# A change to a kernel

A Trainium2 kernel in raw Bass. Each change is traced through the code before it is run; then its result is given, and at the end why.

## The inputs

From the reference program:

~~~python
kernel_name = 'mk_conv_attn_hybrid_d2_conv_nchw256_r2_6672eb'
~~~

The reference program's inputs, by name, type and shape:

~~~text
x: float32 [8, 128, 32, 32]
L0_conv_Wq: float32 [64, 128]
L0_conv_bq: float32 [64]
L0_conv_Wk: float32 [64, 128]
L0_conv_bk: float32 [64]
L0_conv_Wv: float32 [64, 128]
L0_conv_bv: float32 [64]
L0_conv_Wo: float32 [128, 64]
L0_conv_bo: float32 [128]
L1_attn_W_in: float32 [584, 128]
L1_attn_conv_w: float32 [320, 4]
L1_attn_conv_b: float32 [320]
L1_attn_dt_bias: float32 [8]
L1_attn_A_log: float32 [8]
L1_attn_Dp: float32 [8]
L1_attn_gnorm_w: float32 [256]
L1_attn_norm_w: float32 [128]
L1_attn_W_out: float32 [128, 256]
L1_ffn_router_w: float32 [8, 128]
L1_ffn_w1: float32 [8, 128, 128]
L1_ffn_b1: float32 [8, 128]
L1_ffn_w2: float32 [8, 128, 128]
L1_ffn_b2: float32 [8, 128]
~~~

## The kernel

This version passes the check below. Parts that the changes do not touch are left out, as marked.

~~~python
from contextlib import ExitStack
import concourse.bass as bass
from concourse import mybir
ALU = mybir.AluOpType
ACT = mybir.ActivationFunctionType
F32 = mybir.dt.float32
F32R = mybir.dt.float32r
AX_X = mybir.AxisListType.X
AX_XY = mybir.AxisListType.XY
P = 128
BANK = 512
def hybrid_kernel(nc, x, x_tok, wqk, bqk, wv, bv_rows, wo2, bo, ident, fold, group_mean,
# ... lines 13 to 15 left out
    B, C, N = x.shape
# ... lines 17 to 23 left out
    NH = dt_bias.shape[1]
    HD = DI // NH
    DS = 32
    DCONV = conv_w.shape[2]
# ... lines 28 to 33 left out
    with ExitStack() as ctx:
        def sb(name, shape, dt=F32):
            return ctx.enter_context(nc.sbuf_tensor(name, shape, dt))
        def sem(name):
            return ctx.enter_context(nc.semaphore(name))
        ps = ctx.enter_context(nc.psum_tensor("ps", [P, 8, BANK], F32))
        b_qk = sb("b_qk", [P, 1])
        id_f = sb("id_f", [P, P])
        neg_half = sb("neg_half", [P, 2 * NT])
        neg_one = sb("neg_one", [P, NT])
        X = sb("X", [P, B, N])
        bst = sb("bst", [P, NT, 6])
        bmv = sb("bmv", [P, NT, 2])
        bve = sb("bve", [P, 2, NT])
        nmean = sb("nmean", [P, NT])
        rs = sb("rs", [P, B, 2, NT])
        rp1 = sb("rp1", [P, B, NT])
        rnb = sb("rnb", [P, B, 2, NT])
        gst = sb("gst", [P, B, 2, 6])
        gmv = sb("gmv", [P, B, 2])
        gE = sb("gE", [P, B, 2])
        gm = sb("gm", [P, B, 2])
        gvar = sb("gvar", [P, B])
        grs = sb("grs", [P, B])
        w_zh = sb("w_zh", [P, DI + NH], F32R)
# ... lines 59 to 64 stand in the diff
        w_dt = sb("w_dt", [P, 2, NH], F32R)
        dtb = sb("dtb", [P, NH])
        a_neg = sb("a_neg", [P, NH])
        d_col = sb("d_col", [P, 2])
        d_diag = sb("d_diag", [P, 2, P])
        id_mean = sb("id_mean", [P, P])
        decf = sb("decf", [P, 2, DS, NT - 1])
        y_w = sb("y_w", [P, 2, 5, P])
        w_out = y_w[:, :, 4, :]
        g_w = sb("g_w", [P, 2])
        tri_f = sb("tri_f", [P, P])
        ones_f = sb("ones_f", [P, P])
        lhs_c = [sb(f"lhs_c{u}", [P, NT, P], F32R) for u in range(2)]
        rhs_c = [sb(f"rhs_c{u}", [P, NH, P], F32R) for u in range(2)]
# ... lines 79 to 84 left out
        q_a, q_b, k_a = [asb("q_a0", [P, N], F32R)], [asb("q_b0", [P, N], F32R)], [asb("k_a0", [P, N], F32R)]
        xn = asb("xn", [P, N])
        v_f = [asb("v_f0", [P, NT, DV])]
        pt = asb("pt", [P, NT, N])
        q_a.append(asb("q_a1", [P, N], F32R))
        q_b.append(asb("q_b1", [P, N], F32R))
        k_a.append(asb("k_a1", [P, N], F32R))
        v_f.append(asb("v_f1", [P, NT, DV]))
        probs = asb("probs", [P, 2, N])
        xc = asb("xc", [P, B, N])
# ... lines 95 to 97 left out
        o_t = asb("o_t", [P, N])
# ... lines 99 to 111 left out
        xh = msb("xh", [P, N], F32R)
        xl = msb("xl", [P, N], F32R)
        cacc_2 = msb("cacc2", [P, 3, N])
        c_rep = msb("c_rep", [P, N])
# ... lines 116 to 147 left out
        cacc = [msb("cacc0", [P, 3, N]), cacc_1, cacc_2]
# ... lines 149 to 264 left out
        m_tap_ready = sem("m_tap_ready")
        m_conv_ready = sem("m_conv_ready")
        m_silu_ready = sem("m_silu_ready")
        m_dt_ready = sem("m_dt_ready")
        m_exponent_ready = sem("m_exponent_ready")
        m_cumulated = sem("m_cumulated")
        m_rows_ready = sem("m_rows_ready")
        m_x_turned = sem("m_x_turned")
        m_x_gathered = sem("m_x_gathered")
        m_inner_product = sem("m_inner_product")
        m_inner_ready = sem("m_inner_ready")
        m_rows_read = sem("m_rows_read")
        m_row_factors_ready = sem("m_row_factors_ready")
        m_row_factors_written = sem("m_row_factors_written")
        m_row_factors_spread = sem("m_row_factors_spread")
        m_c_spread = sem("m_c_spread")
# ... lines 281 to 307 left out
        lo_banks, hi_banks = ps[:, 0:2, :], ps[:, 2:4, :]
        cum_dram = nc.dram_tensor("cum_dram", (2, 2, NT * NH, P), F32, kind="Internal").ap()
        exp_dram = nc.dram_tensor("exp_dram", (2, NT * NH, P), F32, kind="Internal").ap()
# ... lines 311 to 325 left out
        def group_banks(b, g):
            return ((O, hi_banks, lo_banks), (O, lo_banks, hi_banks), (hi_banks, lo_banks, hi_banks))[min(b, 2)][g]
# ... lines 328 to 337 left out
        def _(sp):
            def load_pictures(b0, b1):
                for b in range(b0, b1):
                    sp.dma_start(xc[:, b, :], x[b]).then_inc(picture_loaded, 16)
                    if b == 0:
                        for dst, src in loads[:9]:
                            sp.dma_start(dst[:], src).then_inc(attn_weights_loaded, 16)
                    sp.wait_ge(picture_loaded, 16 * (b + 1))
            def spread(b, u, first, last):
# ... lines 347 to 350 left out
                if first:
                    load_pictures(4, B)
                    for dst, src in loads[9:]:
                        sp.dma_start(dst[:], src).then_inc(mamba_weights_loaded, 16)
# ... lines 355 to 358 left out
            def decay_rows(b, u, first, last):
                sp.wait_ge(m_rows_ready, b + 1)
                sp.sem_inc(wait_carrier, 1)
                if not first:
                    sp.wait_ge(m_decay_product, NT * (b - 1) + 1)
                    sp.sem_inc(wait_carrier, 1)
                for part, src in ((0, cth), (1, ctl)):
                    sp.dma_start(cum_dram[u, part], src[:].bitcast(F32)).then_inc(m_rows_written, 16)
                sp.wait_ge(m_rows_written, 32 * (b + 1))
                for part in range(2):
                    rows = cum_dram[u, part].rearrange("(c h) t -> c h t", h=NH)
                    sp.dma_start(rhs_c[u][NT * part:NT * part + NT].bitcast(F32), rows).then_inc(m_rows_read, 16)
                    rows = cum_dram[u, part].rearrange("(c h) t -> h c t", h=NH)
                    r0 = 2 * NT + NH * part
                    sp.dma_start(lhs_c[u][r0:r0 + NH].bitcast(F32), rows).then_inc(m_rows_read, 16)
# ... lines 374 to 376 left out
                if b >= 2:
                    sp.wait_ge(m_y_product, NT * (b - 1))
                    sp.sem_inc(wait_carrier, 1)
                for h in range(4):
                    rows = exp_dram[u].rearrange("(o k h) t -> h o k t", o=1, h=4)[h].to_broadcast([DS, 2 * NT, P])
                    dst = c_dec[u][h * DS:(h + 1) * DS].rearrange("p c g t -> p (c g) t")
                    sp.dma_start(dst, rows).then_inc(m_row_factors_spread, 16)
                sp.wait_ge(m_silu_ready, 3 * b + 3)
                sp.sem_inc(wait_carrier, 1)
                if b > 0:
                    sp.wait_ge(m_c_decayed, 2 * b)
                    sp.sem_inc(wait_carrier, 1)
# ... lines 389 to 395 stand in the diff
                sp.sem_inc(wait_carrier, 1)
            scanned(sp, decay_rows)
            sp.wait_ge(m_inner_ready, B)
            sp.sem_inc(out_free, 2)
            for dst, src in expert_loads:
                sp.dma_start(dst[:], src).then_inc(e_weights_loaded, 16)
            for b in range(B):
# ... lines 403 to 405 left out
                sp.sem_inc(out_free, 1)
        @block.gpsimd
        def _(pool):
# ... lines 409 to 416 left out
            for b in range(B):
                if b == 0:
                    pool.wait_ge(tokens_loaded[0], 16 * 2)
                elif b == 2:
                    pool.wait_ge(tokens_loaded[1], 16 * (B - 2))
                xb = X[:, b, :].rearrange("p (t c) -> p t c", c=P)
                nc.gpsimd.tensor_tensor(xb, xb, b_o[:].rearrange("p (o c) -> p o c", o=1).to_broadcast([P, NT, P]),
                                        ALU.add).then_inc(x_biased, 1)
# ... lines 425 to 428 left out
            def norms(b):
# ... lines 430 to 433 left out
                nc.gpsimd.tensor_tensor(rp1[:, b], rs[:, b, 0, :], ones_f[:, 0:NT], ALU.add)
                nc.gpsimd.tensor_tensor(rnb[:, b], rs[:, b], nmean[:].rearrange("p (o t) -> p o t", o=1).to_broadcast([P, 2, NT]),
                                        ALU.mult).then_inc(m_scales_ready, 1)
            def operand(b, u, c):
# ... lines 438 to 441 left out
                nc.gpsimd.tensor_tensor(heads(xdt[c % 2][:]), heads(xs[u][:, c, :]), per_head(dts[b % 3][:, c, :]),
                                        ALU.mult).then_inc(m_xdt_ready, 1)
            def totals(b, u):
                pool.wait_ge(m_row_factors_spread, 64 * (b + 1))
                pool.sem_inc(wait_carrier, 1)
                if not isinstance(b, int) or b > 0:
                    pool.wait_ge(m_state_ready, b)
                    pool.sem_inc(wait_carrier, 1)
                for g in range(2):
                    totals = c_dec[u][:, 1:NT - 1, g, P - 1].rearrange("p (o c) -> p o c", o=1)
                    nc.gpsimd.tensor_copy(decf[:, g, :, 1:NT - 1],
# ... lines 453 to 459 stand in the diff
            def weighted(b, u, part):
                pool.wait_ge(m_wend_ready, b + 1)
                pool.wait_ge(m_x_gathered, 3 * b + 2)
                if not isinstance(b, int) or b > 0:
                    pool.wait_ge(m_increments_product, b)
                c0, c1 = ((0, 4), (4, NT - 1))[part]
                nc.gpsimd.tensor_tensor(
# ... lines 467 to 469 left out
                    ALU.mult).then_inc(m_xw_ready, 1)
# ... lines 471 to 479 left out
            def pieces(b, slot):
                for part, of, at in pool_parts:
                    if slot_of(b, at) == slot and b + 1 < B:
                        part(b + 1, (b + 1) % 2, *of)
# ... lines 484 to 499 left out
            def norm(b, u):
# ... lines 501 to 503 left out
                nc.gpsimd.tensor_tensor(enb[:], ers[:], emv[:, :, 0], ALU.mult).then_inc(e_shift_ready, 1)
                pool.wait_ge(e_shift_ready, 2 * b + 1)
                nc.gpsimd.tensor_tensor(enb[:], enb[:], neg_one[:], ALU.mult).then_inc(e_shift_ready, 1)
            def start_sum(b, u):
# ... lines 508 to 510 left out
                nc.gpsimd.tensor_tensor(acc[u][:].rearrange("p t c -> p (t c)"), X[:, b, :],
                                        un[:].rearrange("p t c -> p (t c)"), ALU.add).then_inc(e_sum_started, 1)
# ... lines 513 to 529 left out
        def _(pe):
# ... lines 531 to 590 left out
            def out_projection(b):
                pe.wait_ge(o_normed, b + 1)
                pe.sem_inc(wait_carrier, 1)
# ... lines 594 to 620 left out
            def attend(b, u, first, last):
                for j in range(NT):
# ... lines 623 to 634 left out
                    if j == 5 and last:
                        group(0, 0, 0, 0)
                        group(0, 0, 0, 1)
# ... lines 638 to 640 left out
            def cols(banks, t, w):
                q = BANK // w
                return banks[:, t // q, (t % q) * w:(t % q + 1) * w]
            def split(o, lhs, rhs):
                nc.tensor.matmul(o, lhs[0], rhs[0], start=True, stop=False)
                nc.tensor.matmul(o, lhs[0], rhs[1], start=False, stop=False)
                return nc.tensor.matmul(o, lhs[1], rhs[0], start=False, stop=True)
            def group(b, u, g, h):
                if h == 0:
                    if g == 0:
# ... lines 651 to 653 left out
                        elif b > 1:
                            pe.wait_ge(m_inner_ready, b)
                    elif g == 1:
                        if b == 1:
                            pe.wait_ge(m_x_gathered, 3)
                        elif b > 1:
                            pe.wait_ge(m_dt_copied, b + 1)
                            pe.wait_ge(m_x_gathered, 3 * b)
                    elif b == 0:
                        pe.wait_ge(m_dt_copied, 1)
                    elif b == 1:
                        pe.wait_ge(m_inner_ready, 1)
# ... lines 666 to 673 stand in the diff
                pe.wait_ge(m_normed, b + 1)
                if b == 1:
                    pe.wait_ge(m_z_ready, 2)
                elif b > 1:
                    pe.wait_ge(m_x_gathered, 3 * b - 2)
                for t in range(NT):
                    last = nc.tensor.transpose(cols(normed_banks(b), t, P), xt[:, t, :], id_f[:])
                last.then_inc(m_normed_turned, 1)
            def steps(b, u):
                pe.wait_ge(m_xl_ready, b + 1)
                for t in range(NT):
                    r = slice(t * P, (t + 1) * P)
                    o = step_banks(b)[:, 0, 2 * t * NH:2 * (t + 1) * NH]
                    nc.tensor.matmul(o, xh[:, r], w_dt[:].rearrange("p k h -> p (k h)"), start=True, stop=False)
                    last = nc.tensor.matmul(o, xl[:, r], w_dt[:].rearrange("p k h -> p (k h)"), start=False, stop=True)
                last.then_inc(m_z_product, 1)
            def gates(b, u, k, h):
# ... lines 691 to 698 left out
                r = slice(h * BANK, (h + 1) * BANK)
                c = slice(g * P, (g + 1) * P)
                last = split(gate_banks(b, g)[:, h, :], (w_zh[:, c], w_zl[:, c]), (xh[:, r], xl[:, r]))
                if h == 1:
                    last.then_inc(m_z_product, 1)
            def turn_x(b, u, g):
                pe.wait_ge(m_silu_ready, 3 * b + g + 1)
# ... lines 706 to 708 left out
                for t in range(NT):
                    last = nc.tensor.transpose(cols((lo_banks, hi_banks)[g], t, P), cacc[b % 3][:, g, t * P:(t + 1) * P], id_f[:])
                last.then_inc(m_x_turned, 1)
            def cumulate(b, u):
# ... lines 713 to 720 left out
            def turn_b(b, u):
                pe.wait_ge(m_silu_ready, 3 * b + 3)
                if 0 < b < B - 1:
                    pe.wait_ge(m_xl_ready, b + 2)
                else:
# ... lines 726 to 741 stand in the diff
                if c == 0:
                    pe.wait_ge(m_rows_read, 64 * (b + 1))
                if n == 0:
                    pe.wait_ge(m_dt_copied, 2)
# ... lines 746 to 752 left out
            def increments(b, u):
                pe.wait_ge(m_x_gathered, 3 * b + 3)
                o = ps[:, 7, 0:2 * DS * (NT - 1)].rearrange("p (g d c) -> p g d c", g=2, c=NT - 1)
                for c in range(NT - 1):
                    if c % 4 == 0:
                        pe.wait_ge(m_xw_ready, 2 * b + 1 + c // 4)
                    for h in range(NH):
                        r = slice(h % 4 * DS, h % 4 * DS + DS)
                        last = nc.tensor.matmul(o[r, h // 4, :, c], b_tok[u][:, c, :], xw[:, c, h * HD:(h + 1) * HD],
                                                start=True, stop=True, tile_position=(0, h % 4 * DS),
                                                skip_group_check=True)
                last.then_inc(m_increments_product, 1)
            def output_rows(b, u, c):
                o = ps[:, 6 + c % 2, 0:DI].rearrange("p (g t) -> p g t", g=2)
                t = slice(c * P, (c + 1) * P)
# ... lines 768 to 771 left out
                for g in range(2):
                    nc.tensor.matmul(o[:, g, :], d_diag[:, g, :], cacc[b % 3][:, g, t], start=(g == 0), stop=False,
                                     skip_group_check=True)
                if c >= 1:
                    for h in range(NH):
                        r = slice(h % 4 * DS, h % 4 * DS + DS)
# ... lines 778 to 794 left out
            def scan(b, u, first, last):
                for c in range(NT):
# ... lines 797 to 799 left out
                    if n == 1:
                        cumulate(1, 1)
# ... lines 802 to 818 left out
                    elif c == 3:
                        pe.wait_ge(m_x_gathered, 3 * B)
                        turn_tokens(0)
                    elif c == 4:
# ... lines 823 to 825 left out
                    elif c == 6:
                        turn_weights(0, 0)
                    elif c == 7:
                        second_biases(0)
# ... lines 830 to 836 stand in the diff
                        part(b + ahead, (b + ahead) % 2, *of)
            Y_BANKS = [(3, 6, 7)[n % 3] for n in range(2 * NE - 1)] + [6]
            def expert(b, u, n):
                e, h = n // 2, n % 2
# ... lines 841 to 843 left out
                r = slice(h * BANK, (h + 1) * BANK)
                split(ps[:, 4 + n % 2, :], (w1_h[:, e, :], w1_l[:, e, :]),
                      (uh[u][:, r], ul[u][:, r])).then_inc(e_hidden_product, 1)
            def second(b, n, first):
# ... lines 848 to 852 left out
                elif not first:
# ... lines 854 to 858 left out
            def turn_tokens(b):
# ... lines 860 to 862 left out
                elif b == 1:
                    pe.wait_ge(e_bias_added, 1)
                for t in range(NT):
                    last = nc.tensor.transpose(cols(lo_banks, t, P), un[:, t, :], id_f[:])
# ... lines 867 to 877 left out
            def turn_weights(b, u):
                pe.wait_ge(e_gates_ready, b + 1)
                pe.sem_inc(wait_carrier, 1)
                nc.tensor.transpose(ps[:, 2, P:2 * P], comb_s[u][:].rearrange("p k t e -> p (k t e)"),
                                    id_f[:]).then_inc(e_gates_turned, 1)
# ... lines 883 to 961 left out
        def _(act):
            def q_high(b, u):
                act.wait_ge(qk_product, b + 1)
                nc.scalar.activation(q_a[u][0:DK].rearrange("p (a n) -> p a n", a=2), O[0:DK],
                                     ACT.Identity, bias=b_qk[0:DK, 0:1]).then_inc(qk_high_ready, 1)
            def k_high(b, u):
                nc.scalar.activation(k_a[u][0:DK].rearrange("p (a n) -> p a n", a=2), O[DK:2 * DK],
                                     ACT.Identity, bias=b_qk[DK:2 * DK, 0:1]).then_inc(qk_high_ready, 1)
            def exponentials(b, u, j, start=False):
# ... lines 971 to 973 left out
                nc.scalar.activation(probs[:, j % 2, :].rearrange("p (a n) -> p a n", a=2), S[j % 2], ACT.Exp,
                                     bias=nmax[:, j:j + 1], accum_out=rsum[u][:, j:j + 1]).then_inc(probs_ready, 1)
# ... lines 976 to 1015 left out
            def two(t):
                return t.rearrange("p (a n) -> p a n", a=2)
            def normed(b, u):
# ... lines 1019 to 1021 left out
                for t in range(NT):
                    last = nc.scalar.activation(xt[:, t, :], X[:, b, t * P:(t + 1) * P], ACT.Identity,
                                                bias=rnb[:, b, 1, t:t + 1], scale=rs[:, b, 1, t:t + 1])
                last.then_inc(m_normed, 1)
            def shortcut(b, u):
                act.wait_ge(m_normed, b + 1)
                for t in range(NT):
                    xb = X[:, b, t * P:(t + 1) * P]
                    last = nc.scalar.activation(xb, xb, ACT.Identity, bias=rnb[:, b, 0, t:t + 1],
                                                scale=rp1[:, b, t:t + 1])
                last.then_inc(m_residual_ready, 1)
            def high(b, u):
                act.wait_ge(m_normed_turned, b + 1)
                nc.scalar.activation(two(xh[:]), normed_banks(b), ACT.Copy).then_inc(m_xh_ready, 1)
# ... lines 1036 to 1042 stand in the diff
                nc.scalar.activation(dtp[:].rearrange("p t k h -> p (t k h)"), step_banks(b)[:, 0, 0:2 * NT * NH],
                                     ACT.Copy).then_inc(m_dt_copied, 1)
            def silus(b, u):
                for g in range(2):
# ... lines 1047 to 1053 stand in the diff
                nc.scalar.preload_act_table_set("natural_log_exp_and_others")
            def softplus(b, u):
                act.wait_ge(m_exponent_ready, 2 * b + 1)
                nc.scalar.activation(dte[:], dta[:], ACT.Exp, scale=-1.0).then_inc(m_softplus_step, 1)
                act.wait_ge(m_softplus_step, 2 * b + 1)
                nc.scalar.activation(dtl[:], dte[:], ACT.Ln, bias=1.0).then_inc(m_softplus_step, 1)
            def gather_x(b, u):
                for g in range(2):
                    act.wait_ge(m_x_turned, 3 * b + g + 1)
                    nc.scalar.activation(xs[u][:, :, g * P:(g + 1) * P].rearrange("p (a t) c -> p a t c", a=2),
                                         (lo_banks, hi_banks)[g].rearrange("p a (t c) -> p a t c", c=P),
# ... lines 1065 to 1073 left out
            def gather_b(b, u):
                act.wait_ge(m_x_turned, 3 * b + 3)
                nc.scalar.activation(b_tok[u][:].rearrange("p t s -> p (t s)"), lo_banks[:, 1, 0:NT * DS],
# ... lines 1077 to 1107 left out
            def token_norm(b):
# ... lines 1109 to 1112 left out
                for t in range(NT):
                    last = nc.scalar.activation(un[:, t, :], X[:, b, t * P:(t + 1) * P], ACT.Identity,
                                                bias=enb[:, t:t + 1], scale=ers[:, t:t + 1])
                last.then_inc(e_normed, 1)
            def token_high(b, u):
                act.wait_ge(e_turned, b + 1)
                nc.scalar.activation(two(uh[u][:]), lo_banks, ACT.Copy).then_inc(e_high_ready, 1)
# ... lines 1120 to 1122 left out
            def gelu(b, n):
# ... lines 1124 to 1126 left out
                nc.scalar.activation(hid[n % 2][:], ps[:, 4 + n % 2, :], ACT.Gelu,
                                     bias=b1_f[:, n // 2:n // 2 + 1]).then_inc(e_hidden_ready, 1)
            def store(b, u):
                act.wait_ge(e_sum_turned, b + 1)
                act.wait_ge(out_free, b + 1)
                nc.scalar.activation(two(o_ch[u][:]), lo_banks, ACT.Copy).then_inc(e_out_ready, 1)
# ... lines 1133 to 1180 left out
        def _(dve):
# ... lines 1182 to 1188 left out
            own = [0]
            def link(ins):
                own[0] += 1
                ins.then_inc(dve_linked, 1)
                dve.wait_ge(dve_linked, own[0])
            def moments(n):
                b = slice(*stat_groups[n])
                nc.vector.tensor_copy(gE[:, b, 0], gmv[:, b, 0])
                link(nc.vector.tensor_tensor(gE[:, b, 1], gmv[:, b, 0], gmv[:, b, 0], ALU.mult))
                nc.vector.tensor_tensor(gE[:, b, 1], gE[:, b, 1], gmv[:, b, 1], ALU.add).then_inc(moments_ready, 1)
            def variances(n):
                b = slice(*stat_groups[n])
# ... lines 1201 to 1203 left out
                link(nc.vector.tensor_tensor(gvar[:, b], gm[:, b, 0], gm[:, b, 0], ALU.mult))
                link(nc.vector.tensor_tensor(gvar[:, b], gm[:, b, 1], gvar[:, b], ALU.subtract))
                nc.vector.tensor_scalar(gvar[:, b], gvar[:, b], 0.0, GN_EPS, ALU.max, ALU.add).then_inc(var_ready, 1)
            def scale_weights():
                dve.wait_ge(mamba_weights_loaded, 16 * (len(loads) - 9 + 2))
                nc.vector.tensor_scalar(w_z[:], w_z[:], n_w[:, 0:1], None, ALU.mult)
                link(nc.vector.tensor_scalar(w_x[:], w_x[:], n_w[:, 0:1], None, ALU.mult))
            def scale_outputs():
                for g in range(2):
                    nc.vector.tensor_scalar(y_w[:, g, 4, :], y_w[:, g, 4, :], g_w[:, g:g + 1], None, ALU.mult)
                    nc.vector.tensor_scalar(d_diag[:, g, :], id_f[:], d_col[:, g:g + 1], None, ALU.mult)
                nc.vector.tensor_scalar(id_mean[:], id_f[:], 1.0 / DI, None, ALU.mult)
            def high_weights():
                nc.vector.tensor_copy(w_zh[:], w_z[:])
                link(nc.vector.tensor_copy(w_xh[:], w_x[:]))
            def decay_operands(u, side):
                dst = (lhs_c, rhs_c)[side][u]
                nc.vector.tensor_copy(dst[:].rearrange("p c t -> p (c t)"), cst_f[:, side, :])
            def low_weights():
# ... lines 1223 to 1228 stand in the diff
                link(nc.vector.tensor_scalar(a_neg[:], a_neg[:], -1.0, None, ALU.mult))
            preparations = {(2, 6.5): (scale_weights, ()), (3, 0.5): (scale_outputs, ()), (3, 6.5): (high_weights, ()),
                            (4, 0.5): (decay_operands, (0, 0)), (4, 6.5): (decay_operands, (0, 1)),
                            (5, 0.5): (decay_operands, (1, 0)), (5, 6.5): (decay_operands, (1, 1)),
                            (6, 0.5): (low_weights, ()), (6, 6.5): (small_weights, ())}
            def normalize(b, n):
                dve.wait_ge(rstd_ready, n + 1)
                nc.vector.tensor_scalar(xn[:].rearrange("p (r c) -> p r c", r=R),
                                        xc[:, b, :].rearrange("p (c r) -> p r c", r=R), gm[:, b, 0:1],
                                        grs[:, bass.ds(b, 1)], ALU.subtract, ALU.mult).then_inc(xn_ready, 1)
            def q_low(b, u):
                dve.wait_ge(qk_high_ready, 2 * b + 1)
                nc.vector.scalar_tensor_tensor(q_a[u][DK:2 * DK].rearrange("p (a n) -> p a n", a=2), O[0:DK],
                                               b_qk[0:DK, 0:1],
                                               q_a[u][0:DK].bitcast(F32).rearrange("p (a n) -> p a n", a=2),
                                               ALU.add, ALU.subtract).then_inc(qk_low_ready, 1)
            def k_low(b, u):
                dve.wait_ge(qk_high_ready, 2 * b + 2)
                nc.vector.scalar_tensor_tensor(k_a[u][DK:2 * DK].rearrange("p (a n) -> p a n", a=2), O[DK:2 * DK],
                                               b_qk[DK:2 * DK, 0:1],
                                               k_a[u][0:DK].bitcast(F32).rearrange("p (a n) -> p a n", a=2),
                                               ALU.add, ALU.subtract).then_inc(qk_low_ready, 1)
            def v_parts(b, u):
                dve.wait_ge(v_product, b + 1)
                v_bias = b_v[:].rearrange("p (o v) -> p o v", o=1).to_broadcast([P, NT, DV])
                nc.vector.tensor_tensor(v_f[u][:], O[:, 0, :].rearrange("p (k v) -> p k v", v=DV), v_bias,
                                        ALU.add).then_inc(v_ready, 1)
# ... lines 1256 to 1262 left out
            def divide(b, u):
# ... lines 1264 to 1267 left out
                nc.vector.tensor_tensor(o_n[:], O[:, 0, :].rearrange("p (k v) -> p k v", v=DV),
                                        rinv[:].rearrange("p (k o) -> p k o", o=1).to_broadcast([P, NT, DV]),
                                        ALU.mult).then_inc(o_normed, 1)
            def residual(b):
# ... lines 1272 to 1274 left out
                nc.vector.tensor_tensor(xb, O, xb, ALU.add).then_inc(x_updated, 1)
            def moments_step(b, ins, k):
                ins.then_inc(m_moments_step, 1)
                dve.wait_ge(m_moments_step, 3 * b + k)
            def token_statistics(b):
                dve.wait_ge(x_updated, b + 1)
                dve.sem_inc(wait_carrier, 1)
# ... lines 1282 to 1284 left out
            def token_moments(b):
                dve.sem_inc(wait_carrier, 1)
# ... lines 1287 to 1293 left out
                nc.vector.scalar_tensor_tensor(bve[:, 1, :], bve[:, 0, :], F32_EPS, bmv[:, :, 1],
                                               ALU.mult, ALU.add).then_inc(m_var_ready, 1)
            divide_at, residual_at, statistics_at, moments_at = 1.5, 2.5, 5.5, 7
            normalize_at, q_low_at, k_low_at, v_at = 1.5, 4, 4.5, 6
            def beside(b, u, first, last, slot):
# ... lines 1299 to 1307 left out
                if (b, slot) in preparations:
                    part, of = preparations[b, slot]
# ... lines 1310 to 1319 left out
            def attend(b, u, first, last):
                for j in range(NT):
# ... lines 1322 to 1329 left out
                    if j == 0 and first:
                        statistics(1).then_inc(dve_linked, 1)
                        own[0] += 1
                        dve.wait_ge(dve_linked, own[0])
# ... lines 1334 to 1346 left out
                    if last and j >= 5:
                        fronts[0]["conv"](0, j - 4)
            def two(t):
                return t.rearrange("p (a n) -> p a n", a=2)
# ... lines 1351 to 1354 left out
            def tile(t, banks=lo_banks):
                return banks[:, t // 4, (t % 4) * P:(t % 4 + 1) * P]
            def front(b, u):
# ... lines 1358 to 1360 left out
                def step(ins):
                    n[0] += 1
                    ins.then_inc(m_dve_step, 1)
                    dve.wait_ge(m_dve_step, DVE_FRONT_STEPS * b + n[0])
                def low():
                    dve.wait_ge(m_xh_ready, b + 1)
# ... lines 1367 to 1379 stand in the diff
                        ins.then_inc(m_conv_ready, 1)
                def steps():
                    dve.wait_ge(m_dt_copied, b + 1)
                    step(nc.vector.tensor_tensor(dtr[:], dtp[:, :, 0, :], dtp[:, :, 1, :], ALU.add))
                    step(nc.vector.tensor_tensor(dtr[:], dtr[:],
                                                 dtb[:].rearrange("p (o h) -> p o h", o=1).to_broadcast([P, NT, NH]),
                                                 ALU.add))
                    nc.vector.scalar_tensor_tensor(dta[:], xf, -1.0, xf, ALU.mult,
                                                   ALU.max).then_inc(m_exponent_ready, 1)
                def softplus(half):
                    if half == 0:
                        dve.wait_ge(m_softplus_step, 2 * b + 2)
                        step(nc.vector.tensor_scalar(dtw[:], dte[:], 1.0, None, ALU.add))
                        nc.vector.reciprocal(dti[:], dtw[:])
                        step(nc.vector.tensor_scalar(dtc[:], dtw[:], -1.0, None, ALU.add))
                        step(nc.vector.tensor_tensor(dtc[:], dte[:], dtc[:], ALU.subtract))
                    else:
                        step(nc.vector.tensor_tensor(dtc[:], dtc[:], dti[:], ALU.mult))
                        step(nc.vector.tensor_tensor(dtl[:], dtl[:], dtc[:], ALU.add))
                        step(nc.vector.scalar_tensor_tensor(df, xf, 0.0, dtl[:], ALU.max, ALU.add))
                        nc.vector.tensor_tensor(dec_a[:].rearrange("p (c h) -> p c h", h=NH), dts[b % 3][:],
                                                a_neg[:].rearrange("p (o h) -> p o h", o=1).to_broadcast([P, NT, NH]),
                                                ALU.mult).then_inc(m_dt_ready, 1)
                def exponents():
# ... lines 1404 to 1413 left out
                def ends():
                    dve.wait_ge(m_factors_ready, b + 1)
                    nc.vector.tensor_tensor(wend[u][:].rearrange("p c h -> p (c h)"), eo[:], df,
                                            ALU.mult).then_inc(m_wend_ready, 1)
                def inner():
                    assert n[0] == DVE_FRONT_STEPS, n
                    dve.wait_ge(m_inner_product, b + 1)
                    nc.vector.tensor_tensor(g_sb[u][:], hi_banks.rearrange("p a (t s) -> p (a t) s", s=P),
                                            tri_f[:].rearrange("p (o s) -> p o s", o=1).to_broadcast([P, NT, P]),
                                            ALU.mult).then_inc(m_inner_ready, 1)
                    dve.wait_ge(m_inner_ready, b + 1)
                return {"low": low, "steps": steps, "conv": conv, "softplus": softplus, "exponents": exponents,
                        "ends": ends, "inner": inner}
            fronts = [front(b, b % 2) for b in range(B)]
            dve_parts = [("conv", (2, 3), 1, -0.25), ("ends", (), 1, 1), ("low", (), 2, 2.75), ("inner", (), 1, 3),
# ... lines 1429 to 1435 stand in the diff
                        fronts[1]["conv"](1 + k // 3, 1 + k % 3)
                if slot == 2:
                    token_statistics(B - 1)
                    token_moments(B - 1)
            def pieces(b, slot):
                for name, of, ahead, at in dve_parts:
                    if slot_of(b, at) == slot and b + ahead < B and not (b == 0 and ahead == 1 and name == "conv"):
                        fronts[b + ahead][name](*of)
            def mixed(n):
                c, u = n % NT, n // NT % 2
                dve.wait_ge(m_decay_ready, n + 1)
                nc.vector.scalar_tensor_tensor(mix[n % 3][:], dcy[n % 3][:], 1.0,
                                               g_sb[u][:, c:c + 1, :].to_broadcast([P, NH, P]),
                                               ALU.min, ALU.mult).then_inc(m_mix_ready, 1)
            def states(b):
                dve.wait_ge(m_increments_product, b + 1)
                dve.wait_ge(m_decf_ready, 2 * b + 2)
                nc.vector.tensor_tensor_scan(state[:].rearrange("p g d c -> p (g d c)"),
                                             decf[:].rearrange("p g d c -> p (g d c)"),
                                             ps[:, 7, 0:2 * DS * (NT - 1)], 0.0, ALU.mult,
                                             ALU.add).then_inc(m_state_ready, 1)
            def mean_square(n):
                if n >= 4:
                    dve.wait_ge(m_rms_ready, n - 3)
                nc.vector.scalar_tensor_tensor(gram[:], ps[:, 6 + n % 2, DI:DI + P], GN2_EPS * DI, id_mean[:], ALU.add,
                                               ALU.mult, accum_out=sve[:, n % 4:n % 4 + 1]).then_inc(m_square_mean_ready, 1)
            def output(n):
# ... lines 1463 to 1467 left out
                nc.vector.scalar_tensor_tensor(xb, ps[:, 6 + n % 2, BANK - P:BANK], srs[:, n % 4:n % 4 + 1], xb,
                                               ALU.mult, ALU.add).then_inc(m_out_added, 1)
            def run_at(parts, slot):
                for part, of, at in parts:
                    if at == slot:
                        part(*of)
            def scan(b, u, first, last):
# ... lines 1475 to 1480 left out
                for c in range(NT):
# ... lines 1482 to 1497 left out
                    nc.vector.tensor_tensor(y_w[:, :, n % 4, :], ps[:, 6 + c % 2, 0:DI].rearrange("p (g t) -> p g t", g=2),
                                            zs[u][:, :, r], ALU.mult).then_inc(m_gated_ready, 1)
# ... lines 1500 to 1521 left out
            def scores(b, u):
                n = [0]
                io = iota[:].rearrange("p (o e) -> p o e", o=1).to_broadcast([P, NT, NE])
                def step(ins):
                    n[0] += 1
                    ins.then_inc(e_dve_step, 1)
                    dve.wait_ge(e_dve_step, EXPERT_STEPS * b + n[0])
                def statistics():
# ... lines 1530 to 1532 left out
                    dve.sem_inc(wait_carrier, 1)
# ... lines 1534 to 1536 left out
                    nc.vector.tensor_scalar(eve[:], emv[:, :, 1], LN_EPS, None, ALU.add).then_inc(e_var_ready, 1)
# ... lines 1538 to 1541 left out
                def largest():
# ... lines 1543 to 1545 left out
                    dve.sem_inc(wait_carrier, 1)
# ... lines 1547 to 1579 left out
                def biases():
# ... lines 1581 to 1583 left out
                    nc.vector.tensor_tensor(sums, lo_banks, sums, ALU.add).then_inc(e_bias_added, 1)
# ... lines 1585 to 1627 left out
            dve.sem_inc(attention_done, 1)
# ... lines 1629 to 1650 left out
def kernel(**inputs):
# ... lines 1652 to 1671 left out
    rows = np.arange(32)
# ... lines 1673 to 1716 left out
~~~

## The check

Each version is built for the chip and then run in the instruction-level simulator with its race detector on. The run must end, and the outputs must be finite and agree with the reference within bounds. A version can fail by a data race, a semaphore race, a deadlock, NaN or inf, wrong values, a read of memory that it has not written, or a refusal by the build. The simulator fills memory that was never written with NaN and refuses most reads of bytes that still belong to an earlier tile.

## Change 1, to the kernel above

~~~diff
--- before.py
+++ after.py
@@ -59,6 +59,7 @@
         w_zl = sb("w_zl", [P, DI + NH], F32R)
         w_xh = sb("w_xh", [P, 3, P], F32R)
         w_xl = sb("w_xl", [P, 3, P], F32R)
+        w_half = [[sb(f"w_half{k}{part}", [P, P], F32R) for part in range(2)] for k in range(2)]
         n_w = sb("n_w", [P, 1])
         cw = sb("cw", [P, 3, DCONV])
         cb = sb("cb", [P, 3])
@@ -389,7 +390,10 @@
                     sp.wait_ge(m_inner_product, b)
                     sp.sem_inc(wait_carrier, 1)
                 for h in range(4):
-                    sp.dma_start(c_rep[h * DS:(h + 1) * DS], cacc[b % 3][DS:2 * DS, 2, :]).then_inc(m_c_spread, 16)
+                    for part in range(2):
+                        r = slice((2 * part + 1) * DS, (2 * part + 2) * DS)
+                        sp.dma_start(c_rep[h * DS:(h + 1) * DS, part * BANK:(part + 1) * BANK],
+                                     cacc[b % 3][r, 2, 0:BANK]).then_inc(m_c_spread, 16)
                 sp.wait_ge(m_rows_read, 64 * (b + 1))
                 sp.sem_inc(wait_carrier, 1)
                 sp.wait_ge(m_row_factors_spread, 64 * (b + 1))
@@ -453,7 +457,7 @@
                                           totals.to_broadcast([P, DS, NT - 2])).then_inc(m_decf_ready, 1)
             def decayed(b, u, g):
                 pool.wait_ge(m_decf_ready, 2 * b + 2)
-                pool.wait_ge(m_c_spread, 64 * (b + 1))
+                pool.wait_ge(m_c_spread, 128 * (b + 1))
                 rows = c_dec[u][:, 1:NT, g, :]
                 nc.gpsimd.tensor_tensor(rows, rows, c_rep[:, P:N].rearrange("p (c t) -> p c t", t=P),
                                         ALU.mult).then_inc(m_c_decayed, 1)
@@ -666,8 +670,18 @@
                     else:
                         pe.wait_ge(m_conv_ready, 3 * b + 1)
                 r = slice(h * BANK, (h + 1) * BANK)
-                last = split(group_banks(b, g)[:, h, :], (w_xh[:, g, :], w_xl[:, g, :]),
-                             (xh[:, r], xl[:, r]))
+                if g < 2:
+                    last = split(group_banks(b, g)[:, h, :], (w_xh[:, g, :], w_xl[:, g, :]), (xh[:, r], xl[:, r]))
+                elif h == 0:
+                    for part in range(2):
+                        q = slice(part * BANK, (part + 1) * BANK)
+                        hi, lo = w_half[0][part], w_half[1][part]
+                        nc.tensor.matmul(group_banks(b, 2)[:, 1, :], hi[:], xh[:, q], start=(part == 0), stop=False)
+                        nc.tensor.matmul(group_banks(b, 2)[:, 1, :], hi[:], xl[:, q], start=False, stop=False)
+                        nc.tensor.matmul(group_banks(b, 2)[:, 1, :], lo[:], xh[:, q], start=False, stop=(part == 1))
+                else:
+                    edge = slice(BANK - DCONV, BANK)
+                    last = split(group_banks(b, 2)[:, 0, edge], (w_half[0][1][:], w_half[1][1][:]), (xh[:, edge], xl[:, edge]))
                 if h == 1:
                     last.then_inc(m_group_product, 1)
             def turn_normed(b, u):
@@ -726,16 +740,17 @@
                     pe.wait_ge(m_x_gathered, 3 * b + 1)
                 pe.sem_inc(wait_carrier, 1)
                 for t in range(NT):
-                    last = nc.tensor.transpose(lo_banks[:, 1, t * DS:(t + 1) * DS], cacc[b % 3][0:DS, 2, t * P:(t + 1) * P],
-                                               id_f[0:DS, 0:DS])
+                    q = slice(t // 4 * 2 * DS, t // 4 * 2 * DS + DS)
+                    last = nc.tensor.transpose(lo_banks[:, 1, t * DS:(t + 1) * DS], cacc[b % 3][q, 2, t % 4 * P:(t % 4 + 1) * P],
+                                               id_f[q, q])
                 last.then_inc(m_x_turned, 1)
             def inner_products(b, u):
                 pe.wait_ge(m_x_gathered, 3 * b + 2)
-                pe.wait_ge(m_c_spread, 64 * (b + 1))
+                pe.wait_ge(m_c_spread, 128 * (b + 1))
                 for t in range(NT):
-                    r = slice(t * P, (t + 1) * P)
-                    last = nc.tensor.matmul(cols(hi_banks, t, P), cacc[b % 3][0:DS, 2, r], c_rep[0:DS, r],
-                                            start=True, stop=True)
+                    q = slice(t // 4 * 2 * DS, t // 4 * 2 * DS + DS)
+                    last = nc.tensor.matmul(cols(hi_banks, t, P), cacc[b % 3][q, 2, t % 4 * P:(t % 4 + 1) * P],
+                                            c_rep[q, t * P:(t + 1) * P], start=True, stop=True)
                 last.then_inc(m_inner_product, 1)
             def decay(n):
                 b, c, u = n // NT, n % NT, n // NT % 2
@@ -830,7 +845,7 @@
             pe_parts = [(gates, (0, 0), 1, 0), (gates, (0, 1), 1, 0), (gates, (1, 0), 1, 0.5), (gates, (1, 1), 1, 0.5), (turn_x, (0,), 1, 2), (turn_x, (1,), 1, 2), (turn_normed, (), 2, 2.5),
                         (inner_products, (), 1, 2.5), (steps, (), 2, 3.5), (turn_b, (), 1, 3.5),
                         (group, (0, 0), 2, 3.5), (group, (0, 1), 2, 3.5), (group, (1, 0), 2, 4.5),
-                        (group, (1, 1), 2, 4.5), (group, (2, 0), 2, 5.5), (group, (2, 1), 2, 5.5), (cumulate, (), 2, 7)]
+                        (group, (1, 1), 2, 4.5), (group, (2, 0), 2, 5.5), (group, (2, 1), 2, 5.5), (cumulate, (), 2, 7.5)]
             def pieces(b, slot):
                 for part, of, ahead, at in pe_parts:
                     if slot_of(b, at) == slot and b + ahead < B:
@@ -1036,7 +1051,11 @@
             def tap(b, u, g):
                 banks = group_banks(b, g)
                 act.wait_ge(m_group_product, 3 * b + g + 1)
-                nc.scalar.activation(two(cacc[b % 3][:, g, :]), banks, ACT.Identity, bias=cb[:, g:g + 1],
+                if g < 2:
+                    dst, src = two(cacc[b % 3][:, g, :]), banks
+                else:
+                    dst, src = cacc[b % 3][:, 2, 0:BANK], banks[:, 1, :]
+                nc.scalar.activation(dst, src, ACT.Identity, bias=cb[:, g:g + 1],
                                      scale=cw[:, g, DCONV - 1:DCONV]).then_inc(m_tap_ready, 1)
             def steps(b, u):
                 act.wait_ge(m_z_product, 3 * b + 1)
@@ -1047,7 +1066,7 @@
                     act.wait_ge(m_conv_ready, 3 * b + g + 1)
                     nc.scalar.activation(cacc[b % 3][:, g, :], cacc[b % 3][:, g, :], ACT.Silu).then_inc(m_silu_ready, 1)
                 act.wait_ge(m_conv_ready, 3 * b + 3)
-                nc.scalar.activation(cacc[b % 3][0:2 * DS, 2, :], cacc[b % 3][0:2 * DS, 2, :], ACT.Silu).then_inc(m_silu_ready, 1)
+                nc.scalar.activation(cacc[b % 3][:, 2, 0:BANK], cacc[b % 3][:, 2, 0:BANK], ACT.Silu).then_inc(m_silu_ready, 1)
                 for k, g in enumerate(gate_order(b)):
                     act.wait_ge(m_z_product, 3 * b + 2 + k)
                     nc.scalar.activation(two(zs[u][:, g, :]), gate_banks(b, g), ACT.Silu).then_inc(m_z_ready, 1)
@@ -1223,6 +1242,11 @@
                 nc.vector.tensor_tensor(w_zl[:], w_z[:], w_zh[:].bitcast(F32), ALU.subtract)
                 nc.vector.tensor_copy(w_dt[:, 0, :], w_zh[:, DI:DI + NH].bitcast(F32))
                 link(nc.vector.tensor_tensor(w_xl[:], w_x[:], w_xh[:].bitcast(F32), ALU.subtract))
+                for halves, w in zip(w_half, (w_xh, w_xl)):
+                    for part in range(2):
+                        own, other = (slice(2 * DS * k, 2 * DS * (k + 1)) for k in (part, 1 - part))
+                        nc.vector.tensor_scalar(halves[part][:, other], id_f[:, other], 0.0, None, ALU.mult)
+                        nc.vector.tensor_copy(halves[part][:, own], w[:, 2, own].bitcast(F32))
             def small_weights():
                 link(nc.vector.tensor_copy(w_dt[:, 1, :], w_zl[:, DI:DI + NH].bitcast(F32)))
                 dve.wait_ge(a_exp_ready, 1)
@@ -1367,13 +1391,14 @@
                     nc.vector.tensor_tensor(two(xl[:]), normed_banks(b), two(xh[:].bitcast(F32)),
                                             ALU.subtract).then_inc(m_xl_ready, 1)
                 def conv(g, k):
-                    rows = P if g < 2 else 2 * DS
-                    banks = group_banks(b, g)[0:rows].rearrange("p a n -> p (a n)")
+                    banks = group_banks(b, g).rearrange("p a n -> p (a n)")
                     if k == 1:
                         dve.wait_ge(m_tap_ready, 3 * b + g + 1)
-                    ins = nc.vector.scalar_tensor_tensor(cacc[b % 3][0:rows, g, k:N], banks[:, 0:N - k],
-                                                         cw[0:rows, g, DCONV - 1 - k:DCONV - k],
-                                                         cacc[b % 3][0:rows, g, k:N], ALU.mult, ALU.add)
+                    if g < 2:
+                        dst, src = cacc[b % 3][:, g, k:N], banks[:, 0:N - k]
+                    else:
+                        dst, src = cacc[b % 3][:, 2, 0:BANK], banks[:, BANK - k:N - k]
+                    ins = nc.vector.scalar_tensor_tensor(dst, src, cw[:, g, DCONV - 1 - k:DCONV - k], dst, ALU.mult, ALU.add)
                     if k < DCONV - 1:
                         step(ins)
                     else:
@@ -1429,7 +1454,7 @@
                          ("steps", (), 2, 4), ("conv", (0, 1), 2, 4), ("conv", (0, 2), 2, 4.5),
                          ("conv", (0, 3), 2, 4.75), ("softplus", (0,), 2, 5), ("conv", (1, 1), 2, 5.5),
                          ("softplus", (1,), 2, 5.75), ("conv", (1, 2), 2, 6), ("conv", (1, 3), 2, 6.5),
-                         ("exponents", (), 2, 7), ("conv", (2, 1), 2, 7), ("conv", (2, 2), 2, 7.5)]
+                         ("conv", (2, 1), 2, 7), ("conv", (2, 2), 2, 7), ("exponents", (), 2, 7.5)]
             def second_front(slot):
                 for k, at in enumerate((-0.25, 0, 0, 0.5, 0.75, 0.75)):
                     if at == slot:
~~~

### Trace

1. The hunks in order.
- Four new SBUF tensors `w_half{k}{part}`, each [128, 128] F32R, 512 B per partition, 2 KiB in all.
- `decay_rows`: four DMAs into `c_rep` become eight, from two row blocks of `cacc[b % 3]`, columns 0:512, each adding 16 to `m_c_spread`.
- `decayed`: the wait goes from 64 to 128 per b.
- `group`: g == 2 is folded, with six matmuls into bank 1 of the pair and three 4-column matmuls into bank 0.
- `turn_b`, `inner_products`: tokens 512 and up are read from partitions 64:96; the second also takes the 128 wait.
- `cumulate` moves from 7 to 7.5 on PE.
- `tap`, `silus`: g == 2 uses 128 rows by 512 columns.
- `low_weights`: sixteen-instruction-free of links, eight writes fill `w_half`.
- `conv`: g == 2 reads `banks[:, BANK - k:N - k]`.
- `dve_parts`: `conv (2, 2)` goes to 7 and `exponents` to 7.5.

2. Correction to the wording of step 1: `low_weights` gains two writes for each of two weights and two parts, so eight instructions, none of them linked. The space grows by 2048 B per partition. The total cannot be formed, because the arena lines are left out.

3. Does the name `own` break `link`? `own, other = (...)` sits inside `low_weights`, so it is local there. `link` uses the `own` list of the enclosing function, and `low_weights` itself never indexes that list. The generator is unpacked at once, so `part` has its current value. For part 0, own is 0:64 and other 64:128; for part 1 they swap. All 128 columns of each tensor are written. The zeros come from `id_f` times 0.0, which is finite.

4. Are the inputs of those copies complete? `w_xh` ends in a `link` in `high_weights` at (3, 6.5). `w_xl` is linked on the line just before the loop. Both are F32R and are read through `.bitcast(F32)`. The zero and copy writes touch disjoint columns, so they need no order between themselves.

5. Who orders these writes before PE reads `w_half`? `low_weights` runs at (6, 0.5). At (6, 6.5) `small_weights` issues `link(nc.vector.tensor_copy(w_dt[:, 1, :], ...))`, whose DVE queue position is behind the eight writes. Then `low()` increments `m_xl_ready`, still later on that queue. The Trainium skill calls the VectorE queue strict FIFO, so a later completion covers the eight writes. PE meets groups 0 and 1 of the same picture first; the exact wait of group 0 is in left-out lines 651 to 653, but xl has to be ready there.

6. Folded product, h == 0. part 0 multiplies tokens 0:512 by weights nonzero only in columns 0:64; part 1 multiplies 512:1024 by weights nonzero in 64:128. All six matmuls go to `[:, 1, :]`, with start only for part 0's first and stop on the last. Rows 0:64 therefore hold tokens 0..511 and rows 64:128 tokens 512..1023. N is 512 fp32, one bank exactly.

7. h == 1: `edge` is 508:512 and the weight is part 1, so bank 0 columns 508..511 hold zeros in rows 0:64 and tokens 508..511 in rows 64:128. `split` has start=True on a different bank from step 6, so its cleared bits do not touch that sum. `last` is set in this branch and carries the increment, so the unset `last` of h == 0 is harmless.

8. Taps on DVE: for k = 1 the source is flat 511..1022, for k = 2 it is 510..1021, for k = 3 it is 509..1020. Each is 512 long and begins within the written edge. Row 0 sees zero history and row 64 sees tokens 511, 510, 509. The sums match a causal convolution. `tap` reads bank 1 alone, shape [128, 512] on both sides. k = 1 waits on `m_tap_ready` at 3b + 3.

9. Do rows 64:128 of `w_x[:, 2, :]`, `cw[:, 2]` and `cb[:, 2]` hold the B and C channels again? The old product used all 128 columns and the old `tap` all 128 rows, so the bytes are written. Whether they are copies or padding depends on the host packing, in left-out lines of `kernel`. The copy takes `w[:, 2, own]` with own = 64:128, which fits a duplicated layout. No printed line shows padding, and this stays open as a value risk.

10. `decay_rows`: part 0 takes rows 32:64, part 1 rows 96:128, both columns 0:512, into `c_rep` columns 0:512 and 512:1024. These are the C rows. Eight DMAs of 16 make 128; at b = 0 the waits ask 128, at b = 1, 256. The next batch is issued only after `m_inner_product` b and `m_c_decayed` 2b, whose producers waited for the full earlier count, so batches do not mix. Any other `m_c_spread` wait would be in unseen lines.

11. `inner_products`: t = 0..3 read partitions 0:32, t = 4..7 read 64:96 on both operands; `c_rep` rows 64:96 are replica h = 2. Outputs go to hi bank 0 for t < 4 and hi bank 1 for t >= 4, so the two row tiles use different banks.

12. `turn_b`: here t = 3 on row tile 0 and t = 4 on row tile 64 both write `lo_banks[:, 1, ...]`, over all 128 partitions. The Trainium skill says two row tiles may not access one bank at once and that the chip raises a collision. It also says MATMULs start and complete in program order. Whether the simulator counts overlapping row tiles as a conflict is not shown; it is a possible fault, not a certain one. `id_f[q, q]` at 64:96 is a proper identity block.

13. Reordering. DVE `exponents` at 7.5 follows `conv (2, 1)` and `(2, 2)` at 7; PE `cumulate` at 7.5 feeds it. Before, both stood at 7, so the pair keeps its relation. `cumulate` needs `m_dt_ready` from `softplus(1)` at 5.75, earlier on DVE. `conv (2, 1)` needs group 2 from PE at 5.5. `step` counts emission order within one front, and the number of steps is unchanged, so the assert on `DVE_FRONT_STEPS` holds. The exact placement of half slots in the PE and DVE `scan` loops is left out; no printed line makes a cycle.

14. `silus` runs on [128, 512] in place after `m_conv_ready` 3b + 3; columns 512:1024 of that group have no reader in the printed lines.

15. Weighing: the arithmetic of the fold, the counts and the orders close. Open are the host packing of rows 64:128 (wrong values) and the row tiles in `turn_b` (bank conflict), with the slot move third. The riskiest new access is `banks[:, BANK - k:N - k]`, closed by the `edge` matmul on columns 508:512. The forecast is a pass.

Verdict before the run: it passes the check (chance of passing: 66 in 100).

### Result

The version failed with a data race.

~~~text
PsumBankConflict: PSUM bank conflict (core 0): PE WRITE(ps) and the earlier PE WRITE(ps) both use PSUM bank 1, partitions 0-31, and nothing orders them: the earlier instruction is PE instruction #1251 and engine PE is only synchronized with PE instructions through #1239. PSUM collision: two Tensor Engine matmuls from different row tiles (stationary operands at SBUF partitions 0 and 64, tiling mode 32x128) write the same PSUM bank quadrant (partitions 0-127 and 0-127) without ordering. The PE array runs different row tiles of one tiling mode concurrently; on trn2 this is NRT error 1004 (PSUM_COLLISION) at 4 or more fp32 columns per matmul and silently wrong sums at 1-2 columns.
Prior Instruction I-2637 :  PE Matmult out=[dt.float32@ps_set+608:[[4096, 128], [1, 32]]] in=[dt.float32@id_f_set:[[128, 32], [1, 32]], dt.float32@cacc0_set+2432:[[3072, 32], [1, 128]]] start_tensor_calc=True stop_tensor_calc=True is_transpose=True tile_size=(32, 128) tile_position=(0, 0) 
Current Instruction I-2638 :  PE Matmult out=[dt.float32@ps_set+640:[[4096, 128], [1, 32]]] in=[dt.float32@id_f_set+8256:[[128, 32], [1, 32]], dt.float32@cacc0_set+198656:[[3072, 32], [1, 128]]] start_tensor_calc=True stop_tensor_calc=True is_transpose=True tile_size=(32, 128) tile_position=(64, 0) 
~~~

## Trying a fix

Step 12 found it: PE instruction #1251, I-2637, is `t = 3` at tile position (0, 0); I-2638 is `t = 4` at (64, 0), both in bank 1. Selecting rows through `id_f[:, q]` over all 128 partitions removes the row tiles without another bank or semaphore.

~~~diff
--- before.py
+++ after.py
@@ -742,6 +742,6 @@
                 for t in range(NT):
                     q = slice(t // 4 * 2 * DS, t // 4 * 2 * DS + DS)
-                    last = nc.tensor.transpose(lo_banks[:, 1, t * DS:(t + 1) * DS], cacc[b % 3][q, 2, t % 4 * P:(t % 4 + 1) * P],
-                                               id_f[q, q])
+                    last = nc.tensor.matmul(lo_banks[:, 1, t * DS:(t + 1) * DS], cacc[b % 3][:, 2, t % 4 * P:(t % 4 + 1) * P],
+                                            id_f[:, q], start=True, stop=True)
                 last.then_inc(m_x_turned, 1)
             def inner_products(b, u):
~~~

All eight products now use the whole array, so queue order suffices in bank 1. Each multiplies 128 finite rows by an identity slice, giving the same 32 B columns per token; counts and space stay. `inner_products` still uses two row tiles, but in separate banks. The weights' rows 64:128 and the moves to 7.5 rest on left-out lines and may hide a second fault, so a pass is likely but not sure. Chance of passing: 73 in 100.

The patched version passed the check.

The run confirms that the race is gone and the outputs agree; the patched version was not run on a chip. It cures the fault: `turn_b` no longer uses two row tiles, and no wait is added. It gives up the 32-row operands and the transpose mode there, since `nc.tensor.transpose` becomes `nc.tensor.matmul`; the fold stays. The forecast's "The weights' rows 64:128" should read columns: the copy takes `w[:, 2, own]`. The second fault that it allowed for in left-out lines did not show in the run.

## Why change 1 failed

The rule that decides the case is on the Trainium skill's PSUM page: different row tiles may not access one bank at the same time, and software has to order them. Disjoint columns do not help. Before the change, all eight transposes of `turn_b` read `cacc[b % 3][0:DS, ...]`, a single row tile, so queue order was enough.

A chip would meet this fault: that page measured the collision error for such writes from 4 fp32 columns per matmul, and each of these writes `DS`, 32 columns.

The trace in hindsight. Step 12 found the place and the rule, then set them aside. It offered in-order start and completion of matmuls as a counterweight, but the same page makes the exception itself for different row tiles. The loop holds no wait between t = 3 and t = 4, so the missing order could be read from the code. Step 15 then forecast a pass over it, and called `banks[:, BANK - k:N - k]` the riskiest new access, although the writes of `turn_b` were.

Step 11 shows that the rule was understood: in `inner_products` the two row tiles fall in different banks of `hi_banks`.

Step 13 is right that its pair keeps its relation: PE `cumulate` and DVE `exponents` both move from 7 to 7.5. On DVE, `exponents` stood ahead of `conv (2, 1)` and now follows it and `conv (2, 2)`. That is not the reported fault.

Step 9's open value risk about rows 64:128 did not show in the run of the patched version, which has the same fold. For `w_x[:, 2, :]` that step, too, should say columns 64:128; for `cw` and `cb` rows is right.

To carry over. When a change moves matmul or transpose operands to another start partition, list the row tile and PSUM bank of each instruction; on trn2, two row tiles of one tiling mode that write one bank in a shared 32-partition quadrant need a semaphore wait or an explicit drain between them, even on the one PE queue and in disjoint columns; otherwise their writes must go to different banks or quadrants, or the operands must be arranged so that one row tile does all the writes.
